# A change to a kernel

A Trainium2 kernel in raw Bass. Each change is traced through the code before it is run; then its result is given, and at the end why.

## The inputs

The reference program's inputs, by name, type and shape:

~~~text
x: float32 [4, 512, 512]
itok_BxS_13_99985: int32 [4, 512]
ctx_2048: float32 [4, 512, 512]
L0_ffn_norm_w: float32 [512]
L0_ffn_gate_w: float32 [32, 512]
L0_ffn_w13: float32 [32, 512, 512]
L0_ffn_w2: float32 [32, 256, 512]
L0_ffn_shared_gate_w: float32 [512, 256]
L0_ffn_shared_up_w: float32 [512, 256]
L0_ffn_shared_down_w: float32 [256, 512]
~~~

## The kernel

This version passes the check below. Parts that the changes do not touch are left out, as marked.

~~~python
from contextlib import ExitStack
import concourse.bass as bass
from concourse import mybir
F32 = mybir.dt.float32
F32R = mybir.dt.float32r
BF16 = mybir.dt.bfloat16
I32 = mybir.dt.int32
U32 = mybir.dt.uint32
ALU = mybir.AluOpType
ACT = mybir.ActivationFunctionType
AX = mybir.AxisListType
P = 128
D = 512
C = D // P
TOKENS = 2048
G = TOKENS // P
E1 = 4
VOCAB = 25000
PER_EXPERT = VOCAB // E1
E2 = 32
K = 4
INNER = 256
CI = INNER // P
CAP = 2 * TOKENS * K // E2
MAX1 = 20
MAX2 = 96
MIN_PAIRS = 8
BACK1 = 7
BACK2 = 3
BACK_ADD = 8
RING = 4
MIN_QUADS = MIN_PAIRS // 2
TILE_BASE = P
STEP_PAIRS1 = MAX1 // 2 + 1
STEP_PAIRS = MAX2 // 2 + 1
STEP_ADDS = (MAX2 + BACK_ADD) // 2 + 1
PAD = P
LN_EPS = 1e-5
RMS_EPS = 1e-6
W_SETS = 3
HL = C + CI
WARM = 24
class Memory:
    pass
class Tile:
    def __init__(self, pair, off):
        self.off = off
        self.n = 2 * pair + off
        self.half = pair + off // 2
        self.par = off % 2
class Slot:
    def __init__(self, quad, off, rel):
        self.rel = rel
        self.n = RING * quad + off
        self.par = off % 2
        self.ring = off % RING
        self.turn = quad + off // RING
def wait(eng, sem, value):
    if isinstance(value, int) and value <= 0:
        return
    eng.wait_ge(sem, value)
def pipeline(eng, pairs, skews, emit, look=lambda pair: None):
    deepest = max(s for _, s in skews)
    first = (deepest + 3) // 2
    for pair in range(first):
        look(pair)
        for b in range(2):
            for part, s in skews:
                if 2 * pair + b - s >= 0:
                    emit(part, Tile(pair, b - s))
    if callable(pairs):
        pairs = pairs()
    with eng.Fori(first, pairs) as pair:
        look(pair)
        for b in range(2):
            for part, s in skews:
                emit(part, Tile(pair, b - s))
    look(pairs)
    for b in range(deepest):
        for part, s in skews:
            if b - s < 0:
                emit(part, Tile(pairs, b - s))
def pipeline4(eng, quads, skews, emit, look=lambda pair: None):
    deepest = max(s for _, s in skews)
    first = (deepest + 2 * RING - 1) // RING
    def body(quad):
        for u in range(RING // 2):
            look(2 * quad + u)
            for b in range(2):
                for part, s in skews:
                    t = Slot(quad, 2 * u + b - s, b - s)
                    if not isinstance(t.n, int) or t.n >= 0:
                        emit(part, t)
    for quad in range(first):
        body(quad)
    with eng.Fori(first, quads) as quad:
        body(quad)
    look(2 * quads)
    for b in range(deepest):
        for part, s in skews:
            if b - s < 0:
                emit(part, Slot(quads, b - s, b - s))
class Chain:
    def __init__(self, eng, sem):
        self.eng, self.sem, self.n = eng, sem, 0
    def __call__(self, ins):
        self.n += 1
        ins.then_inc(self.sem, 1)
        self.eng.wait_ge(self.sem, self.n)
def tensors(nc, m, top):
    sb = m.sb
    m.ident = sb("ident", [P, P], F32, top)
    m.before = sb("before", [P, P], F32, top)
    m.ones = sb("ones", [P, P], F32, top)
    m.ones_b = sb("ones_b", [P, P], BF16, top)
    m.before_b = sb("before_b", [P, P], BF16, top)
    m.iota_row = sb("iota_row", [P, P], F32, top)
    m.part_id = sb("part_id", [P, 1], F32, top)
    m.pad_row = sb("pad_row", [P, 1], F32, top)
    m.minus_half = sb("minus_half", [P, 2], F32, top)
    m.tokcol = sb("tokcol", [P, G], F32, top)
    m.normw = sb("normw", [P, D], F32, top)
    m.ghl = sb("ghl", [P, C, 2 * E2], F32R, top)
    m.gather1 = sb("gather1", [P, MAX1], I32, top)
    m.scatter1 = sb("scatter1", [P, MAX1], I32, top)
    m.tab1 = sb("tab1", [1, 2, STEP_PAIRS1], I32, top)
    m.gather2 = sb("gather2", [P, MAX2 + RING], I32, top)
    m.scatter2 = sb("scatter2", [P, MAX2], I32, top)
    m.weight2 = sb("weight2", [P, MAX2], F32, top)
    m.tab2 = sb("tab2", [1, 4, STEP_ADDS], I32, top)
    m.topw = sb("topw", [P, G, K], F32, top)
    m.last_part = sb("last_part", [P, P], F32, top)
    m.wh_s = sb("wh_s", [P, HL, D], F32R, top)
    m.wl_s = sb("wl_s", [P, HL, D], F32R, top)
    m.both = sb("both", [P, (RING + 1) * D], F32, top)
    m.tokens = m.both[:, 0:RING * D].rearrange("p (b n) -> p b n", b=RING)
def number_of_pairs(eng, entry, most):
    return eng.value_load(entry, min_val=0, max_val=most // 2 - MIN_PAIRS) + MIN_PAIRS
def number_of_quads(eng, entry):
    return eng.value_load(entry, min_val=0, max_val=MAX2 // RING - MIN_QUADS) + MIN_QUADS
def pack(dve, k, packed, entries, back, base, pairs):
    two = entries.rearrange("p (q b) -> p b q", b=2)
    digit = lambda i: two[:, i % 2, i // 2:i // 2 + pairs]
    k(dve.tensor_copy(packed, digit(back)))
    for i in range(back - 1, -1, -1):
        k(dve.scalar_tensor_tensor(out=packed, in0=packed, scalar=float(base), in1=digit(i), op0=ALU.mult, op1=ALU.add))
def looked_up(eng, row, back, base, found):
    def look(pair):
        v = eng.value_load(row[:, bass.ds(pair, 1)], min_val=0, max_val=base ** (back + 1) - 1)
        for i in range(back + 1):
            found[i - back] = (v // base ** i) % base
    return look
def semaphores(nc, stack, prefix, names):
    return {n: stack.enter_context(nc.semaphore(prefix + n)) for n in names}
def three_products(pe, acc, left_hi, left_lo, right_hi, right_lo, start, stop):
    pe.matmul(acc, left_hi, right_hi, start=start, stop=False)
    pe.matmul(acc, left_hi, right_lo, start=False, stop=False)
    return pe.matmul(acc, left_lo, right_hi, start=False, stop=stop)
def keep_busy(pe, m, acc, times):
    for _ in range(times):
        pe.matmul(acc[:, 0:P], m.ones_b[:], m.before_b[:], start=True, stop=True)
def build(nc, m):
    with ExitStack() as top:
        m.sb = lambda name, shape, dt, stack: stack.enter_context(nc.sbuf_tensor(name, shape, dt))
        tensors(nc, m, top)
        m.s = {n: top.enter_context(nc.semaphore(n)) for n in (
            "consts", "chain0", "chain1", "ctx_hi", "ctx_split", "gate_hi", "gate_split", "counted",
            "onehot", "table", "tid_loaded", "norm_loaded", "gate_loaded", "sh_loaded", "sh_hi", "prefix", "zero_pad",
            "ctx_loaded0", "ctx_loaded1", "ctx_loaded2", "ctx_loaded3", "carried", "sh_lo", "listed", "ranked", "counts", "stored",
            "rows0", "rows1", "rows2", "rows3")}
        m.carry = lambda eng: eng.sem_inc(m.s["carried"], 1)
        with ExitStack() as st:
            m.cth = m.sb("cth", [P, E1, C, D], F32R, st)
            m.ctl = m.sb("ctl", [P, E1, C, D], F32R, st)
            context(nc, m)
        with ExitStack() as st:
            m.wh = m.sb("wh", [P, W_SETS, HL, D], F32R, st)
            m.wl = m.sb("wl", [P, W_SETS, HL, D], F32R, st)
            m.raw = m.sb("raw", [P, 2, HL, D], F32, st)
            shared_routing_and_experts(nc, m)
def context(nc, m):
    with ExitStack() as st:
        def sb(name, shape, dt=F32):
            return m.sb(name, shape, dt, st)
        def ps(name, shape):
            return st.enter_context(nc.psum_tensor(name, shape, F32))
        s = semaphores(nc, st, "c_", (
            "gx0", "gx1", "xr", "stat1", "mv1", "var1", "rstd1", "h", "t1",  "t1hi", "t1lo", "g1", "sil", "a",
            "bias1", "t2", "t2hi", "t2lo", "g2", "x1", "stat2", "mv2", "var2", "rstd2", "affine", "x2", "hn", "base",  "hb0", "hb1", "gi", "si"))
        gx, hbs = (s["gx0"], s["gx1"]), (s["hb0"], s["hb1"])
        KEPT = 8
        xg = m.tokens[:, 0:2]
        xr = sb("c_xr", [P, KEPT, D])
        h = sb("c_h", [P, 2, D])
        halves = sb("c_halves", [P, 4, 2, C, P], F32R)
        hth, htl, ath, atl = (halves[:, i] for i in range(4))
        a = sb("c_a", [P, 2, D])
        x1 = sb("c_x1", [P, 2, D])
        x2 = m.tokens[:, 2:4]
        hb = sb("c_hb", [P, 2, 2, D])
        stat = sb("c_stat", [P, 2, 2, 6])
        mv = sb("c_mv", [P, 2, 2, 2])
        rs1 = sb("c_rs1", [P, 2, 3])
        rs2 = sb("c_rs2", [P, 2, 4])
        affine = sb("c_affine", [P, 2, 3])
        gidx = sb("c_gidx", [P, 2], I32)
        sidx = sb("c_sidx", [P, 2], I32)
        ps_t1, ps_t2, ps_z = (ps(n, [P, D]) for n in ("ps_t1", "ps_t2", "ps_z"))
        ps_y = [ps(f"ps_y{i}", [P, D]) for i in range(2)]
        ps_prefix, ps_table = (ps(n, [P, D]) for n in ("ps_prefix", "ps_table"))
        ps_cnt, ps_rank = ps_prefix[:, 0:E1], ps_prefix[:, E1:E1 + G * E1]
        ps_list = ps_table[:, 0:MAX1]
        SHARED = 6
        STATIC = 12
        craw = sb("craw", [P, E1, C, D])
        sraw = sb("sraw", [P, HL, D])
        graw = sb("graw", [P, C, E2])
        zeros = m.both[:, RING * D:]
        tidi = sb("tidi", [P, G], I32)
        tidf = sb("tidf", [P, G])
        M = sb("M1", [P, G, E1], BF16)
        reach = sb("reach1", [P, E1 + 1, G])
        slots = sb("slots1", [P, G, E1])
        row = sb("row1", [P, 8, E1])
        rowi = sb("row1i", [P, E1], I32)
        sel = sb("sel1", [P, 4, G])
        seli = sb("sel1i", [P, 3, G], I32)
        hot = halves[:].rearrange("p i b c n -> p (i b c n)")[:, 0:G * (P + MAX1)].rearrange("p (g n) -> p g n", g=G)
        tabf = sb("tab1f", [P, 3, MAX1])
        cmp = sb("cmp1", [1, MAX1 + 1, E1])
        tbf = sb("tb1f", [1, 2, BACK1 + MAX1 + 1])
        block = st.enter_context(nc.Block())
        def moving(n):
            return not isinstance(n, int) or n >= STATIC
        def piece(n):
            return slice(2 * (n - SHARED), 2 * (n - SHARED) + 2)
        @block.sync
        def _(sp):
            sp.dma_start(tidi[:], m.tid).then_inc(m.s["tid_loaded"], 16)
            for e in range(E1):
                sp.dma_start(craw[:, e], m.ctx_w[e]).then_inc(m.s[f"ctx_loaded{e}"], 16)
                if e == 0:
                    sp.dma_start(graw[:], m.gate_w).then_inc(m.s["gate_loaded"], 16)
            for q in gx:
                sp.wait_ge(q, 16)
            sp.dma_start(m.normw[:], m.norm_w.to_broadcast([P, D])).then_inc(m.s["norm_loaded"], 16)
            sp.dma_start(sraw[:, 0:C, 0:INNER], m.sg.rearrange("(c p) n -> p c n", p=P)).then_inc(m.s["sh_loaded"], 16)
            sp.dma_start(sraw[:, 0:C, INNER:D], m.su.rearrange("(c p) n -> p c n", p=P)).then_inc(m.s["sh_loaded"], 16)
            sp.dma_start(sraw[:, C:HL, :], m.sd.rearrange("(c p) n -> p c n", p=P)).then_inc(m.s["sh_loaded"], 16)
            sp.wait_ge(m.s["consts"], 2)
            sp.dma_start(m.out[TOKENS:TOKENS + PAD, :], zeros).then_inc(m.s["zero_pad"], 16)
            sp.wait_ge(m.s["zero_pad"], 16)
            sp.wait_ge(s["hb0"], 16 * 8)
            sp.wait_ge(s["hb1"], 16 * 8)
            for i in range(RING):
                if i == 2:
                    sp.wait_ge(m.s["stored"], 1)
                sp.dma_start(m.tokens[:, i], m.hb_dram[i * P:(i + 1) * P, 0:D]).then_inc(m.s[f"rows{i}"], 16)
        @block.gpsimd
        def _(pool):
            k = Chain(pool, m.s["chain0"])
            k(nc.gpsimd.memset(m.ones[:], 1.0))
            nc.gpsimd.memset(m.ones_b[:], 1.0)
            nc.gpsimd.affine_select(out=m.ident[:], in_=m.ones[:], compare_op=ALU.is_equal, fill=0.0, base=0,
                                    pattern=[[-1, P]], channel_multiplier=1)
            k(nc.gpsimd.affine_select(out=m.before[:], in_=m.ones[:], compare_op=ALU.is_gt, fill=0.0, base=0,
                                      pattern=[[1, P]], channel_multiplier=-1))
            nc.gpsimd.tensor_copy(m.before_b[:], m.before[:])
            nc.gpsimd.iota(m.iota_row[:], pattern=[[1, P]], base=0, channel_multiplier=0,
                           allow_small_or_imprecise_dtypes=True)
            nc.gpsimd.iota(m.tokcol[:], pattern=[[P, G]], base=1, channel_multiplier=1,
                           allow_small_or_imprecise_dtypes=True)
            nc.gpsimd.iota(m.pad_row[:], pattern=[[0, 1]], base=TOKENS + 1, channel_multiplier=1,
                           allow_small_or_imprecise_dtypes=True).then_inc(m.s["consts"], 1)
            nc.gpsimd.iota(m.part_id[:], pattern=[[0, 1]], base=0, channel_multiplier=1,
                           allow_small_or_imprecise_dtypes=True)
            nc.gpsimd.affine_select(out=m.last_part[:], in_=m.ones[:], compare_op=ALU.is_equal, fill=0.0, base=1 - P,
                                    pattern=[[0, P]], channel_multiplier=1)
            nc.gpsimd.memset(m.minus_half[:], -0.5)
            k(nc.gpsimd.memset(zeros, 0.0))
            pool.sem_inc(m.s["consts"], 1)
            def pairs():
                pool.wait_ge(m.s["listed"], 2)
                return number_of_pairs(pool, m.tab1[0:1, 1, 0:1], MAX1)
            def emit(part, t):
                if part == "gather":
                    wait(pool, s["xr"], t.n - 1)
                    wait(pool, s["h"], t.n - 1)
                    wait(pool, gx[t.par], 16 * t.half)
                    if moving(t.n):
                        pool.wait_ge(s["gi"], t.n - STATIC + 1)
                        rows = gidx[:, t.par:t.par + 1]
                    else:
                        wait(pool, m.s["listed"], 1)
                        rows = m.gather1[:, t.n:t.n + 1]
                    m.carry(pool)
                    pool.indirect_dma_start(xg[:, t.par], None, m.x, bass.IndirectOffsetOnAxis(ap=rows, axis=0)).then_inc(gx[t.par], 16)
                elif part == "rstd1":
                    pool.wait_ge(s["mv1"], t.n + 1)
                    wait(pool, s["h"], t.n - 1)
                    m.carry(pool)
                    nc.gpsimd.tensor_scalar(rs1[:, t.par, 0:1], mv[:, 0, t.par, 1:2], 1.0, LN_EPS, ALU.mult, ALU.add).then_inc(s["var1"], 1)
                    pool.wait_ge(s["var1"], t.n + 1)
                    nc.gpsimd.tensor_tensor(rs1[:, t.par, 1:2], rs1[:, t.par, 0:1], m.minus_half[:, 0:1], ALU.pow).then_inc(s["rstd1"], 1)
                    pool.wait_ge(s["rstd1"], t.n + 1)
                    m.carry(pool)
                    nc.gpsimd.tensor_scalar(rs1[:, t.par, 2:3], mv[:, 0, t.par, 0:1], rs1[:, t.par, 1:2], -1.0,
                                            ALU.mult, ALU.mult).then_inc(s["bias1"], 1)
                elif part == "rstd2":
                    pool.wait_ge(s["mv2"], t.n + 1)
                    wait(pool, s["x2"], t.n - 1)
                    m.carry(pool)
                    var = mv[:, 1, t.par, 1:2]
                    nc.gpsimd.tensor_scalar(rs2[:, t.par, 0:1], var, 1.0, LN_EPS, ALU.mult, ALU.add)
                    nc.gpsimd.tensor_scalar(rs2[:, t.par, 1:2], var, 1.0 + RMS_EPS, RMS_EPS * LN_EPS, ALU.mult, ALU.add).then_inc(s["var2"], 1)
                    pool.wait_ge(s["var2"], t.n + 1)
                    nc.gpsimd.tensor_tensor(rs2[:, t.par, 2:4], rs2[:, t.par, 0:2], m.minus_half[:], ALU.pow).then_inc(s["rstd2"], 1)
                    pool.wait_ge(s["rstd2"], t.n + 1)
                    m.carry(pool)
                    nc.gpsimd.tensor_scalar(affine[:, t.par, 0:1], rs2[:, t.par, 2:3], 1.0, None, ALU.add)
                    nc.gpsimd.tensor_scalar(affine[:, t.par, 1:3], rs2[:, t.par, 2:4], mv[:, 1, t.par, 0:1], -1.0,
                                            ALU.mult, ALU.mult).then_inc(s["affine"], 1)
                elif part == "scatter":
                    wait(pool, hbs[t.par], 16 * t.half)
                    pool.wait_ge(s["si"], t.n + 1)
                    pool.wait_ge(s["hn"], t.n + 1)
                    pool.wait_ge(s["base"], t.n + 1)
                    m.carry(pool)
                    pool.indirect_dma_start(m.hb_dram, bass.IndirectOffsetOnAxis(ap=sidx[:, t.par:t.par + 1], axis=0),
                                            hb[:, t.par].rearrange("p a n -> p (a n)"), None,
                                            bounds_check=TOKENS - 1, oob_is_err=False).then_inc(hbs[t.par], 16)
            pipeline(pool, pairs, [("scatter", 10), ("rstd1", 2), ("rstd2", 7), ("gather", 0)], emit)
            m.carry(pool)
            count = number_of_pairs(pool, m.tab1[0:1, 1, 0:1], MAX1)
            for q in hbs:
                pool.wait_ge(q, 16 * count)
            pool.sem_inc(m.s["stored"], 1)
        @block.tensor
        def _(pe):
            pe.wait_ge(m.s["consts"], 1)
            pe.wait_ge(m.s["counted"], 1)
            for g in range(G):
                mm = pe.matmul(ps_cnt, m.ones_b[:], M[:, g, :], start=(g == 0), stop=(g == G - 1))
            mm.then_inc(m.s["counts"], 1)
            pe.matmul(ps_rank, m.before_b[:], M[:].rearrange("p g e -> p (g e)"), start=True, stop=False, skip_group_check=True)
            for g in range(1, G):
                mm = pe.matmul(ps_rank[:, g * E1:], m.ones_b[:], M[:, 0:G - g].rearrange("p g e -> p (g e)"), start=False,
                               stop=(g == G - 1), skip_group_check=True)
            mm.then_inc(m.s["ranked"], 1)
            for i in range(G):
                pe.wait_ge(m.s["onehot"], i // C + 1)
                mm = pe.matmul(ps_list, hot[:, i, 0:P], hot[:, i, P:P + MAX1], start=(i == 0), stop=(i == G - 1))
            mm.then_inc(m.s["table"], 1)
            pe.wait_ge(m.s["listed"], 2)
            pairs = number_of_pairs(pe, m.tab1[0:1, 1, 0:1], MAX1)
            expert = {}
            def turn(dst, src):
                for c in range(C):
                    mm = pe.transpose(dst[:, c * P:(c + 1) * P], src[:, c * P:(c + 1) * P], m.ident[:])
                return mm
            def product(dst, hi, lo, t):
                e = bass.ds(expert[t.off], 1)
                for c in range(C):
                    mm = three_products(pe, dst[:], hi[:, t.par, c], lo[:, t.par, c], m.cth[:, e, c, :], m.ctl[:, e, c, :],
                                        c == 0, c == C - 1)
                return mm
            def emit(part, t):
                if part == "t1":
                    if isinstance(t.n, int) and t.n <= 1:
                        pe.wait_ge(s["mv1"], 1)
                        keep_busy(pe, m, ps_z, WARM)
                    pe.wait_ge(s["h"], t.n + 1)
                    wait(pe, s["t1lo"], t.n)
                    turn(ps_t1, h[:, t.par]).then_inc(s["t1"], 1)
                elif part == "g1":
                    pe.wait_ge(m.s["ctx_split"], expert[t.off] + 1)
                    pe.wait_ge(s["t1lo"], t.n + 1)
                    wait(pe, s["a"], t.n)
                    product(ps_z, hth, htl, t).then_inc(s["g1"], 1)
                elif part == "t2":
                    pe.wait_ge(s["a"], t.n + 1)
                    wait(pe, s["t2lo"], t.n)
                    turn(ps_t2, a[:, t.par]).then_inc(s["t2"], 1)
                elif part == "g2":
                    pe.wait_ge(s["t2lo"], t.n + 1)
                    wait(pe, s["x1"], t.n - 1)
                    product(ps_y[t.par], ath, atl, t).then_inc(s["g2"], 1)
            pipeline(pe, pairs, [("t1", 3), ("t2", 5), ("g1", 4), ("g2", 6)], emit,
                     looked_up(pe, m.tab1[0:1, 0, :], BACK1, E1, expert))
            pe.wait_ge(m.s["stored"], 1)
            keep_busy(pe, m, ps_z, WARM)
        @block.scalar
        def _(act):
            def high(e):
                act.wait_ge(m.s[f"ctx_loaded{e}"], 16)
                nc.scalar.activation(m.cth[:, e], craw[:, e], ACT.Copy).then_inc(m.s["ctx_hi"], 1)
            act.wait_ge(m.s["consts"], 2)
            nc.scalar.activation(a[:, 0, 0:2], m.minus_half[:], ACT.Silu)
            high(0)
            act.wait_ge(m.s["gate_loaded"], 16)
            nc.scalar.activation(m.ghl[:, :, 0:E2], graw[:], ACT.Copy).then_inc(m.s["gate_hi"], 1)
            high(1)
            high(2)
            act.wait_ge(m.s["listed"], 2)
            pairs = number_of_pairs(act, m.tab1[0:1, 1, 0:1], MAX1)
            def emit(part, t):
                if part == "weights":
                    if isinstance(t.n, int):
                        if t.n == 2:
                            high(3)
                        if SHARED <= t.n < SHARED + HL // 2:
                            wait(act, m.s["sh_loaded"], 48)
                            nc.scalar.activation(m.wh_s[:, piece(t.n)], sraw[:, piece(t.n)], ACT.Copy).then_inc(m.s["sh_hi"], 1)
                elif part == "keep":
                    act.wait_ge(gx[t.par], 16 * (t.half + 1))
                    wait(act, s["x1"], t.n - KEPT + 1)
                    kept = xr[:, bass.ds(t.n % KEPT, 1), :]
                    nc.scalar.activation(kept, xg[:, t.par:t.par + 1, :], ACT.Copy).then_inc(s["xr"], 1)
                elif part == "silu":
                    act.wait_ge(s["g1"], t.n + 1)
                    wait(act, s["t2"], t.n - 1)
                    nc.scalar.activation(a[:, t.par], ps_z[:], ACT.Silu).then_inc(s["sil"], 1)
                elif part == "t1hi":
                    act.wait_ge(s["t1"], t.n + 1)
                    wait(act, s["g1"], t.n - 1)
                    nc.scalar.activation(hth[:, t.par].rearrange("p c n -> p (c n)"), ps_t1[:], ACT.Copy).then_inc(s["t1hi"], 1)
                elif part == "t2hi":
                    act.wait_ge(s["t2"], t.n + 1)
                    wait(act, s["g2"], t.n - 1)
                    nc.scalar.activation(ath[:, t.par].rearrange("p c n -> p (c n)"), ps_t2[:], ACT.Copy).then_inc(s["t2hi"], 1)
                elif part == "h":
                    act.wait_ge(s["bias1"], t.n + 1)
                    act.wait_ge(gx[t.par], 16 * (t.half + 1))
                    wait(act, s["t1"], t.n - 1)
                    nc.scalar.activation(h[:, t.par], xg[:, t.par], ACT.Identity, bias=rs1[:, t.par, 2:3],
                                         scale=rs1[:, t.par, 1:2]).then_inc(s["h"], 1)
                elif part == "x2":
                    act.wait_ge(s["affine"], t.n + 1)
                    wait(act, s["hn"], t.n - 1)
                    nc.scalar.activation(x2[:, t.par], x1[:, t.par], ACT.Identity, bias=affine[:, t.par, 2:3],
                                         scale=rs2[:, t.par, 3:4]).then_inc(s["x2"], 1)
                elif part == "base":
                    act.wait_ge(s["affine"], t.n + 1)
                    wait(act, hbs[t.par], 16 * t.half)
                    nc.scalar.activation(hb[:, t.par, 1], x1[:, t.par], ACT.Identity, bias=affine[:, t.par, 1:2],
                                         scale=affine[:, t.par, 0:1]).then_inc(s["base"], 1)
            pipeline(act, pairs, [("base", 9), ("x2", 8), ("t1hi", 3), ("t2hi", 5), ("keep", 2), ("weights", 0), ("h", 2), ("silu", 4)], emit)
        @block.vector
        def _(dve):
            k = Chain(dve, m.s["chain1"])
            def low(e):
                dve.wait_ge(m.s["ctx_hi"], e + 1)
                dve.tensor_tensor(m.ctl[:, e], craw[:, e], m.cth[:, e].bitcast(F32), ALU.subtract).then_inc(m.s["ctx_split"], 1)
# ... lines 454 to 482 left out
            def column(ap, n):
                return ap.rearrange("p (g o) -> p g o", o=1).to_broadcast([P, ap.shape[1], n])
# ... lines 485 to 511 left out
            pairs = number_of_pairs(dve, m.tab1[0:1, 1, 0:1], MAX1)
            def emit(part, t):
                if part == "third":
                    if isinstance(t.n, int) and t.n == 3:
                        low(2)
                elif part == "weights":
                    if isinstance(t.n, int):
                        if t.n == 4:
                            low(3)
                        if SHARED <= t.n < SHARED + HL // 2:
                            dve.wait_ge(m.s["sh_hi"], t.n - SHARED + 1)
                            dve.tensor_tensor(m.wl_s[:, piece(t.n)], sraw[:, piece(t.n)], m.wh_s[:, piece(t.n)].bitcast(F32),
                                              ALU.subtract).then_inc(m.s["sh_lo"], 1)
                elif part == "stats1":
                    dve.wait_ge(gx[t.par], 16 * (t.half + 1))
                    dve.bn_stats(stat[:, 0, t.par, :], xg[:, t.par]).then_inc(s["stat1"], 1)
                    dve.wait_ge(s["stat1"], t.n + 1)
                    m.carry(dve)
                    dve.bn_aggr(mv[:, 0, t.par, :], stat[:, 0, t.par, :]).then_inc(s["mv1"], 1)
                elif part == "index":
                    if moving(t.n):
                        dve.wait_ge(gx[t.par], 16 * t.half)
                        m.carry(dve)
                        dve.tensor_copy(gidx[:, t.par:t.par + 1], m.gather1[:, bass.ds(t.n, 1)]).then_inc(s["gi"], 1)
                elif part == "rows":
                    wait(dve, hbs[t.par], 16 * t.half)
                    m.carry(dve)
                    dve.tensor_copy(sidx[:, t.par:t.par + 1], m.scatter1[:, bass.ds(t.n, 1)]).then_inc(s["si"], 1)
                elif part == "a":
                    dve.wait_ge(s["sil"], t.n + 1)
                    dve.tensor_tensor(a[:, t.par], a[:, t.par], ps_z[:], ALU.mult).then_inc(s["a"], 1)
                elif part == "t1lo":
                    dve.wait_ge(s["t1hi"], t.n + 1)
                    dve.tensor_tensor(htl[:, t.par].rearrange("p c n -> p (c n)"), ps_t1[:],
                                      hth[:, t.par].rearrange("p c n -> p (c n)").bitcast(F32), ALU.subtract).then_inc(s["t1lo"], 1)
                elif part == "t2lo":
                    dve.wait_ge(s["t2hi"], t.n + 1)
                    dve.tensor_tensor(atl[:, t.par].rearrange("p c n -> p (c n)"), ps_t2[:],
                                      ath[:, t.par].rearrange("p c n -> p (c n)").bitcast(F32), ALU.subtract).then_inc(s["t2lo"], 1)
                elif part == "x1":
                    dve.wait_ge(s["g2"], t.n + 1)
                    dve.wait_ge(s["xr"], t.n + 1)
                    wait(dve, s["base"], t.n - 1)
                    kept = xr[:, bass.ds(t.n % KEPT, 1), :]
                    dve.tensor_tensor(x1[:, t.par:t.par + 1, :], kept, ps_y[t.par][:].rearrange("p (o n) -> p o n", o=1),
                                      ALU.add).then_inc(s["x1"], 1)
                    dve.wait_ge(s["x1"], t.n + 1)
                    dve.bn_stats(stat[:, 1, t.par, :], x1[:, t.par]).then_inc(s["stat2"], 1)
                    dve.wait_ge(s["stat2"], t.n + 1)
                    m.carry(dve)
                    dve.bn_aggr(mv[:, 1, t.par, :], stat[:, 1, t.par, :]).then_inc(s["mv2"], 1)
                elif part == "hn":
                    dve.wait_ge(s["x2"], t.n + 1)
                    if isinstance(t.n, int) and t.n == 0:
                        dve.wait_ge(m.s["norm_loaded"], 16)
                    wait(dve, hbs[t.par], 16 * t.half)
                    dve.tensor_tensor(hb[:, t.par, 0], x2[:, t.par], m.normw[:], ALU.mult).then_inc(s["hn"], 1)
            pipeline(dve, pairs, [("stats1", 2), ("index", 0), ("third", 0), ("x1", 7), ("t1lo", 3), ("t2lo", 5), ("rows", 9), ("hn", 9), ("weights", 0), ("a", 4)], emit)
def hots_of(i):
    done = lambda n: min(G, (3 * n) // 2)
    return range(done(i - 2), done(i - 1)) if i >= 2 else range(0)
def shared_routing_and_experts(nc, m):
    with ExitStack() as st:
        def sb(name, shape, dt=F32):
            return m.sb(name, shape, dt, st)
        def ps(name, shape):
            return st.enter_context(nc.psum_tensor(name, shape, F32))
# ... lines 579 to 583 left out
        LOAN = HL * D // (2 * C * P)
        PIECES = HL // 2
        TILED, TURNED = 12, 14
# ... lines 587 to 603 left out
        M = sb("r_m", [P, G, E2], BF16)
# ... lines 605 to 616 left out
        seli = m.normw[:, 0:3 * G * K].bitcast(I32).rearrange("p (r g k) -> p r g k", r=3, g=G)
        slotval = m.normw[:, 3 * G * K:6 * G * K].rearrange("p (g k v) -> p g k v", g=G, k=K)
        whi = sb("r_whi", [P, G, K], F32R)
        tbf = both[0:1, 0:12 * STEP_ADDS].rearrange("p (r n) -> p r n", r=6)
        e = semaphores(nc, st, "e_", (
            "gx0", "gx1", "gx2", "gx3", "gi", "si", "add0", "add1", "add2", "add3", "t1", "t1hi", "t1lo", "g1", "sil", "a", "t2", "t2hi", "t2lo", "g2",
            "y", "listed", "hi_rows_a", "hi_rows_b", "hi_rows_c", "lo_rows_a", "lo_rows_b", "lo_rows_c"))
        e_gx, e_add = (e["gx0"], e["gx1"], e["gx2"], e["gx3"]), (e["add0"], e["add1"], e["add2"], e["add3"])
        e_xg = xg
        e_y = [ranked, chosen[:, 0:D], chosen[:, D:2 * D], m.normw[:]]
        gidx = sb("e_gidx", [P, RING], I32)
        sidx = sb("e_sidx", [P, RING], I32)
        e_xth, e_xtl = xth[:, 0], xtl[:, 0]
        hn_rows = m.hb_dram.rearrange("t (a n) -> (t a) n", a=2)
        ROWS = {"rows_a": slice(0, 2), "rows_b": slice(2, 4), "rows_c": slice(4, 6)}
        ps_t = [ps(f"sps_t{i}", [P, D]) for i in range(2)]
        ps_gu = [ps(f"sps_gu{i}", [P, D]) for i in range(2)]
        ps_y, ps_table, ps_rank, ps_cols = (ps(n, [P, D]) for n in ("sps_y", "sps_table", "sps_rank", "sps_cols"))
        turned = (ps_t[0], ps_t[1], ps_y, ps_rank)
        logit = [b[:, 0:2 * E2].rearrange("p (j e) -> p j e", j=2) for b in (ps_table, ps_cols)]
        ps_r = ps_table[:, 0:3 * MAX2]
        ps_cnt = ps_cols[:, 0:E2]
        ps_e, ps_first = (ps_cols[0:1, E2 + i * P:E2 + (i + 1) * P] for i in range(2))
        ps_over = ps_cols[:, E2 + 2 * P:E2 + 3 * P]
        ps_last = ps_cols[:, E2 + 3 * P:E2 + 3 * P + MAX2]
        e_t1, e_t2, e_py = (ps_cols, ps_rank), ps_table, ps_t
        block = st.enter_context(nc.Block())
        def halves(q):
            if q >= LOAN:
                return xth[:, q - LOAN], xtl[:, q - LOAN]
            part = slice(q * 2 * C * P, (q + 1) * 2 * C * P)
            return [w[:, W_SETS - 1].rearrange("p r n -> p (r n)")[:, part].rearrange("p (j c n) -> p j c n", j=2, c=C)
                    for w in (m.wh, m.wl)]
        def turned_hi(i):
            return halves(i // 2)[0][:, i % 2]
        def turned_lo(i):
            return halves(i // 2)[1][:, i % 2]
        def piece(n):
            return n // PIECES, slice(2 * (n % PIECES), 2 * (n % PIECES) + 2)
        @block.sync
        def _(sp):
            for i in range(RING, G):
                wait(sp, s["t1"], i - RING + 1)
                sp.dma_start(xg[:, i % RING], m.hb_dram[i * P:(i + 1) * P, 0:D]).then_inc(gx[i % RING], 16)
            for x in range(2):
                sp.dma_start(m.raw[:, x], m.experts_w[x]).then_inc(raw[x], 16)
            for i in range(RING):
                rows = slice(i * TOKENS // RING, (i + 1) * TOKENS // RING)
                sp.dma_start(m.out[rows, :], m.hb_dram[rows, D:2 * D]).then_inc(s["base"], 16)
            sp.wait_ge(s["w_lo"], PIECES)
            sp.dma_start(m.raw[:, 0], m.experts_w[2]).then_inc(raw[0], 16)
            sp.wait_ge(s["base"], 16 * RING)
            sp.wait_ge(s["w_lo"], 2 * PIECES)
            def load(n, par):
                ex = bass.ds(n, 1)
                sp.dma_start(m.raw[:, par], m.experts_w[ex].rearrange("o p r n -> p (o r) n")).then_inc(raw[par], 16)
            load(W_SETS, 1)
            sp.wait_ge(e["lo_rows_c"], W_SETS)
            load(W_SETS + 1, 0)
            with sp.Fori(2, E2 // 2 - 1) as q:
                sp.wait_ge(e["lo_rows_c"], 2 * q)
                load(2 * q + 1, 1)
                sp.wait_ge(e["lo_rows_c"], 2 * q + 1)
                load(2 * q + 2, 0)
            sp.wait_ge(e["lo_rows_c"], E2 - 2)
            load(E2 - 1, 1)
            sp.wait_ge(raw[0], 16 * (E2 // 2))
            sp.wait_ge(raw[1], 16 * (E2 // 2))
        @block.gpsimd
        def _(pool):
            pool.wait_ge(s["base"], 16 * RING)
            def first_rows(n):
                pool.indirect_dma_start(e_xg[:, n], None, hn_rows, bass.IndirectOffsetOnAxis(ap=m.gather2[:, n:n + 1], axis=0)
                                        ).then_inc(e_gx[n], 16)
            for i in range(G):
                pool.wait_ge(s["y"], i + 1)
                wait(pool, sums[i % 2], 16 * (i // 2))
                pool.dma_start(m.out[i * P:(i + 1) * P, :], y[:, i % 2], accum_op=ALU.add).then_inc(sums[i % 2], 16)
                if i == G - 3:
                    pool.wait_ge(e["listed"], 1)
                    first_rows(0)
                    first_rows(1)
            for n in range(2):
                pool.wait_ge(sums[n], 16 * (G // 2))
                first_rows(2 + n)
            quads = number_of_quads(pool, m.tab2[0:1, 2, 0:1])
            first = {}
            def look(pair, rel=-BACK_ADD):
                v = pool.value_load(m.tab2[0:1, 3, bass.ds(pair, 1)], min_val=RING * TILE_BASE + RING, max_val=TILE_BASE * TILE_BASE - 1)
                first[rel], first[rel + 1] = v % TILE_BASE, v // TILE_BASE
            def emit(part, t):
                if part == "gather":
                    if isinstance(t.n, int) and t.n < RING:
                        return
                    wait(pool, e["t1"], t.n - RING + 1)
                    pool.wait_ge(e["gi"], t.n - RING + 1)
                    m.carry(pool)
                    pool.indirect_dma_start(e_xg[:, t.ring], None, hn_rows, bass.IndirectOffsetOnAxis(ap=gidx[:, t.ring:t.ring + 1], axis=0)
                                            ).then_inc(e_gx[t.ring], 16)
                elif part == "add":
                    pool.wait_ge(e["si"], t.n + 1)
                    pool.wait_ge(e["y"], t.n + 1)
                    if isinstance(t.n, int):
                        for q in range(t.n):
                            pool.wait_ge(e_add[q % RING], 16 * (q // RING + 1))
                    else:
                        if t.rel > 1 - BACK_ADD and t.par == 0:
                            look(2 * quads + (t.rel + BACK_ADD) // 2, t.rel)
                        for q in range(RING):
                            pool.wait_ge(e_add[q], 16 * ((first[t.rel] + (RING - 1 - q)) // RING))
                    m.carry(pool)
                    pool.indirect_dma_start(m.out, bass.IndirectOffsetOnAxis(ap=sidx[:, t.ring:t.ring + 1], axis=0), e_y[t.ring], None,
                                            compute_op=ALU.add).then_inc(e_add[t.ring], 16)
            pipeline4(pool, quads, [("gather", 0), ("add", BACK_ADD)], emit, look)
            for q in e_add:
                pool.wait_ge(q, 16 * quads)
            m.carry(pool)
        @block.tensor
        def _(pe):
            def turn(dst, src, n):
                for c in range(n):
                    mm = pe.transpose(dst[:, c * P:(c + 1) * P], src[:, c * P:(c + 1) * P], m.ident[:])
                return mm
            def logits(q):
                pe.wait_ge(s["t1lo"], 2 * q + 2)
                wait(pe, s["lrow"], q - 1)
                hi, lo = halves(q)
                acc = ps_gu[q % 2][0:E2, 0:2 * P].rearrange("p (j n) -> p j n", j=2)
                for c in range(C):
                    mm = three_products(pe, acc, m.ghl[:, c, 0:E2], m.ghl[:, c, E2:], hi[:, :, c], lo[:, :, c], c == 0, c == C - 1)
                mm.then_inc(s["logits"], 1)
            def back(q):
                pe.wait_ge(s["lrow"], q + 1)
                wait(pe, s["shifted"], q - 1)
                for j in range(2):
                    mm = pe.transpose(logit[q % 2][:, j], lraw[:, q % 2, j * P:(j + 1) * P], m.ident[0:E2, 0:E2])
                mm.then_inc(s["back"], 1)
            for q in range(G // 2):
                for i in (2 * q, 2 * q + 1):
                    pe.wait_ge(gx[i % RING], 16 * (i // RING + 1))
                    wait(pe, s["t1lo"], i - RING + 1)
                    turn(turned[i % RING], xg[:, i % RING], C).then_inc(s["t1"], 1)
                if q >= 1:
                    logits(q - 1)
                if q >= 2:
                    back(q - 2)
            logits(G // 2 - 1)
            back(G // 2 - 2)
            back(G // 2 - 1)
            def g1(i):
                wait(pe, s["a"], i - 1)
                for c in range(C):
                    mm = three_products(pe, ps_gu[i % 2][:], turned_hi(i)[:, c], turned_lo(i)[:, c], m.wh_s[:, c], m.wl_s[:, c],
                                        c == 0, c == C - 1)
                mm.then_inc(s["g1"], 1)
            def t2(i):
                pe.wait_ge(s["a"], i + 1)
                wait(pe, s["t2lo"], i - 1)
                turn(ps_t[i % 2], a[:, i % 2], CI).then_inc(s["t2"], 1)
            def g2(i):
                pe.wait_ge(s["t2lo"], i + 1)
                wait(pe, s["y"], i)
                for c in range(CI):
                    mm = three_products(pe, ps_y[:], ath[:, i % 2, c], atl[:, i % 2, c], m.wh_s[:, C + c], m.wl_s[:, C + c],
                                        c == 0, c == CI - 1)
                mm.then_inc(s["g2"], 1)
            def table(g):
                for i in range(K):
                    pe.wait_ge(s["hot"], g * K + i + 1)
                    pe.matmul(ps_r, hot[:, g % 2 * K + i, 0:P], hot[:, g % 2 * K + i, P:], start=(g == 0 and i == 0),
                              stop=(g == G - 1 and i == K - 1)).then_inc(s["table"], 1)
            g1(0)
            g1(1)
            pe.wait_ge(s["marked"], 1)
            for g in range(G):
                mm = pe.matmul(ps_cnt, m.ones_b[:], M[:, g, :], start=(g == 0), stop=(g == G - 1))
            mm.then_inc(s["counted"], 1)
            pe.matmul(ps_rank[:], m.before_b[:], M[:].rearrange("p g e -> p (g e)"), start=True, stop=False, skip_group_check=True)
            for g in range(1, G):
                mm = pe.matmul(ps_rank[:, g * E2:], m.ones_b[:], M[:, 0:G - g].rearrange("p g e -> p (g e)"), start=False,
                               stop=(g == G - 1), skip_group_check=True)
            mm.then_inc(s["ranked"], 1)
            t2(0)
            for i in range(2, G + 2):
                if i < G:
                    g1(i)
                if i <= G:
                    t2(i - 1)
                for g in hots_of(i - 2):
                    table(g)
                if i == TILED:
                    pe.wait_ge(s["tile_col"], 1)
                    pe.matmul(ps_e, cols[:, 0:1], m.ident[:], start=True, stop=True)
                    pe.matmul(ps_first, cols[:, 1:2], m.ident[:], start=True, stop=True)
                    pe.matmul(ps_over, over_col, m.ident[:], start=True, stop=True).then_inc(s["tile_row"], 1)
                if i == TURNED + 1:
                    pe.wait_ge(s["slots"], 1)
                    pe.matmul(ps_last, m.last_part[:], tabf[:, 1, :], start=True, stop=True).then_inc(s["last_row"], 1)
                g2(i - 2)
            pe.wait_ge(e["listed"], 1)
            pe.wait_ge(s["w_lo"], 2 * PIECES)
            keep_busy(pe, m, e_t1[0], WARM)
            quads = number_of_quads(pe, m.tab2[0:1, 2, 0:1])
            expert = {}
            def emit(part, t):
                if part == "t1":
                    pe.wait_ge(e_gx[t.ring], 16 * (t.turn + 1))
                    wait(pe, e["t1lo"], t.n - 1)
                    turn(e_t1[t.par], e_xg[:, t.ring], C).then_inc(e["t1"], 1)
                elif part == "g1":
                    w = bass.ds(expert[t.rel] % W_SETS, 1)
                    pe.wait_ge(e["lo_rows_b"], expert[t.rel] + 1)
                    pe.wait_ge(e["t1lo"], t.n + 1)
                    wait(pe, e["a"], t.n - 1)
                    for c in range(C):
                        mm = three_products(pe, ps_gu[t.par][:], e_xth[:, t.par, c], e_xtl[:, t.par, c], m.wh[:, w, c, :], m.wl[:, w, c, :],
                                            c == 0, c == C - 1)
                    mm.then_inc(e["g1"], 1)
                elif part == "t2":
                    pe.wait_ge(e["a"], t.n + 1)
                    wait(pe, e["t2lo"], t.n)
                    turn(e_t2, a[:, t.par], CI).then_inc(e["t2"], 1)
                elif part == "g2":
                    w = bass.ds(expert[t.rel] % W_SETS, 1)
                    pe.wait_ge(e["lo_rows_c"], expert[t.rel] + 1)
                    pe.wait_ge(e["t2lo"], t.n + 1)
                    wait(pe, e["y"], t.n - 1)
                    for c in range(CI):
                        mm = three_products(pe, e_py[t.par][:], ath[:, t.par, c], atl[:, t.par, c], m.wh[:, w, C + c, :],
                                            m.wl[:, w, C + c, :], c == 0, c == CI - 1)
                    mm.then_inc(e["g2"], 1)
            pipeline4(pe, quads, [("t1", 0), ("g1", 1), ("t2", 2), ("g2", 3)], emit, looked_up(pe, m.tab2[0:1, 0, :], BACK2, E2, expert))
        @block.scalar
        def _(act):
# ... lines 851 to 883 left out
            act.wait_ge(e["listed"], 1)
            quads = number_of_quads(act, m.tab2[0:1, 2, 0:1])
            for part in ROWS:
                act.sem_inc(e["hi_" + part], W_SETS - 1)
            split = {}
            def emit(part, t):
                if part == "silu":
                    act.wait_ge(e["g1"], t.n + 1)
                    wait(act, e["t2"], t.n - 1)
                    nc.scalar.activation(a[:, t.par], ps_gu[t.par][:, 0:INNER], ACT.Silu).then_inc(e["sil"], 1)
                elif part == "t1hi":
                    act.wait_ge(e["t1"], t.n + 1)
                    wait(act, e["g1"], t.n - 1)
                    nc.scalar.activation(e_xth[:, t.par].rearrange("p c n -> p (c n)"), e_t1[t.par][:], ACT.Copy).then_inc(e["t1hi"], 1)
                elif part == "t2hi":
                    act.wait_ge(e["t2"], t.n + 1)
                    wait(act, e["g2"], t.n - 1)
                    nc.scalar.activation(ath[:, t.par].rearrange("p c n -> p (c n)"), e_t2[:, 0:INNER], ACT.Copy).then_inc(e["t2hi"], 1)
                elif part == "y":
                    act.wait_ge(e["g2"], t.n + 1)
                    wait(act, e_add[t.ring], 16 * t.turn)
                    nc.scalar.activation(e_y[t.ring], e_py[t.par][:], ACT.Copy, scale=m.weight2[:, bass.ds(t.n, 1)]).then_inc(e["y"], 1)
                elif part == "third":
                    if isinstance(t.n, int) and t.n < len(ROWS):
                        third = list(ROWS)[t.n]
                        act.wait_ge(raw[0], 32)
                        nc.scalar.activation(m.wh[:, W_SETS - 1, ROWS[third], :], m.raw[:, 0, ROWS[third], :], ACT.Copy
                                             ).then_inc(e["hi_" + third], 1)
                elif part in ROWS:
                    x = split[t.rel]
                    with act.If(x > 0):
                        act.wait_ge(raw[0], 16 * (x // 2 + 1))
                        act.wait_ge(raw[1], 16 * ((x + 1) // 2))
                        wait(act, e["g2" if part == "rows_c" else "g1"], t.n)
                        nc.scalar.activation(m.wh[:, bass.ds(x % W_SETS, 1), ROWS[part], :], m.raw[:, bass.ds(x % 2, 1), ROWS[part], :],
                                             ACT.Copy).then_inc(e["hi_" + part], 1)
            pipeline4(act, quads, [("y", 4), ("t1hi", 0), ("rows_c", 3), ("rows_a", 1), ("silu", 1), ("t2hi", 2), ("rows_b", 2), ("third", 0)], emit,
                     looked_up(act, m.tab2[0:1, 1, :], BACK2, E2, split))
        @block.vector
        def _(dve):
            k_ = Chain(dve, s["chain"])
            def over_tokens(ap):
                return ap.to_broadcast([P, G, E2])
# ... lines 927 to 950 left out
            def low_a(i):
                dve.wait_ge(s["sil"], i + 1)
                dve.tensor_tensor(a[:, i % 2], a[:, i % 2], ps_gu[i % 2][:, INNER:D], ALU.mult).then_inc(s["a"], 1)
            def t2lo(i):
                dve.wait_ge(s["t2hi"], i + 1)
                dve.tensor_tensor(atl[:, i % 2].rearrange("p c n -> p (c n)"), ps_t[i % 2][:, 0:INNER],
                                  ath[:, i % 2].rearrange("p c n -> p (c n)").bitcast(F32), ALU.subtract).then_inc(s["t2lo"], 1)
            def low_piece(n):
                x, rows = piece(n)
                dve.wait_ge(s["w_hi"], n + 1)
                dve.tensor_tensor(m.wl[:, x, rows], m.raw[:, x, rows], m.wh[:, x, rows].bitcast(F32), ALU.subtract).then_inc(s["w_lo"], 1)
# ... lines 962 to 1014 left out
            for i in range(2, TURNED):
# ... lines 1016 to 1021 left out
                if i == TILED - 3:
                    k_(dve.tensor_scalar(some[:, 0, :], row[:, 4, :], float(BACK2), m.part_id[:, 0:1], ALU.add, ALU.is_le))
                    dve.tensor_reduce(cols[:, 0:1], some[:, 0, :], AX.X, ALU.add)
                    dve.tensor_scalar(some[:, 1, :], row[:, 4, :], float(BACK_ADD), m.part_id[:, 0:1], ALU.add, ALU.is_le)
                    k_(dve.tensor_scalar(row[:, 6, :], row[:, 5, :], float(CAP // P), None, ALU.add))
                    dve.tensor_tensor(some[:, 1, :], some[:, 1, :], row[:, 4, :], ALU.mult)
# ... lines 1028 to 1034 left out
                if i == TILED:
# ... lines 1036 to 1048 left out
                    k_(dve.tensor_copy(m.tab2[:, 0:2, 0:STEP_PAIRS], tbf[:, 2:4, 0:STEP_PAIRS]))
                    pair = tbf[:, 4, :].rearrange("p (q b) -> p b q", b=2)
                    k_(dve.scalar_tensor_tensor(out=tbf[:, 5, 0:STEP_ADDS], in0=pair[:, 1], scalar=float(TILE_BASE), in1=pair[:, 0],
                                                op0=ALU.mult, op1=ALU.add))
                    k_(dve.tensor_copy(m.tab2[:, 3, :], tbf[:, 5, 0:STEP_ADDS]))
# ... lines 1054 to 1076 left out
            t2lo(G - 1)
            quads = number_of_quads(dve, m.tab2[0:1, 2, 0:1])
            for part in ROWS:
                dve.sem_inc(e["lo_" + part], W_SETS - 1)
            split = {}
            def emit(part, t):
                if part == "index":
                    wait(dve, e_gx[t.ring], 16 * t.turn)
                    m.carry(dve)
                    dve.tensor_copy(gidx[:, t.ring:t.ring + 1], m.gather2[:, bass.ds(t.n, 1)]).then_inc(e["gi"], 1)
                elif part == "rows":
                    wait(dve, e_add[t.ring], 16 * t.turn)
                    m.carry(dve)
                    dve.tensor_copy(sidx[:, t.ring:t.ring + 1], m.scatter2[:, bass.ds(t.n, 1)]).then_inc(e["si"], 1)
                elif part == "a":
                    dve.wait_ge(e["sil"], t.n + 1)
                    dve.tensor_tensor(a[:, t.par], a[:, t.par], ps_gu[t.par][:, INNER:D], ALU.mult).then_inc(e["a"], 1)
                elif part == "t1lo":
                    dve.wait_ge(e["t1hi"], t.n + 1)
                    dve.tensor_tensor(e_xtl[:, t.par].rearrange("p c n -> p (c n)"), e_t1[t.par][:],
                                      e_xth[:, t.par].rearrange("p c n -> p (c n)").bitcast(F32), ALU.subtract).then_inc(e["t1lo"], 1)
                elif part == "t2lo":
                    dve.wait_ge(e["t2hi"], t.n + 1)
                    dve.tensor_tensor(atl[:, t.par].rearrange("p c n -> p (c n)"), e_t2[:, 0:INNER],
                                      ath[:, t.par].rearrange("p c n -> p (c n)").bitcast(F32), ALU.subtract).then_inc(e["t2lo"], 1)
                elif part == "third":
                    if isinstance(t.n, int) and t.n < len(ROWS):
                        third = list(ROWS)[t.n]
                        dve.wait_ge(e["hi_" + third], W_SETS)
                        dve.tensor_tensor(m.wl[:, W_SETS - 1, ROWS[third], :], m.raw[:, 0, ROWS[third], :],
                                          m.wh[:, W_SETS - 1, ROWS[third], :].bitcast(F32), ALU.subtract).then_inc(e["lo_" + third], 1)
                elif part in ROWS:
                    x = split[t.rel]
                    w = bass.ds(x % W_SETS, 1)
                    with dve.If(x > 0):
                        dve.wait_ge(e["hi_" + part], x + 1)
                        dve.tensor_tensor(m.wl[:, w, ROWS[part], :], m.raw[:, bass.ds(x % 2, 1), ROWS[part], :],
                                          m.wh[:, w, ROWS[part], :].bitcast(F32), ALU.subtract).then_inc(e["lo_" + part], 1)
            pipeline4(dve, quads, [("index", -RING), ("t1lo", 0), ("rows", 4), ("rows_c", 3), ("rows_a", 1), ("a", 1), ("t2lo", 2), ("rows_b", 2), ("third", 0)], emit,
                     looked_up(dve, m.tab2[0:1, 1, :], BACK2, E2, split))
def kernel(x, itok_BxS_13_99985, ctx_2048, L0_ffn_norm_w, L0_ffn_gate_w, L0_ffn_w13, L0_ffn_w2,
# ... lines 1118 to 1128 left out
    given = {n: nc.dram_tensor(n, a.shape, mybir.dt.from_np(a.dtype), kind="ExternalInput").ap() for n, a in arrays.items()}
# ... lines 1130 to 1134 left out
    m.out = nc.dram_tensor("out", (TOKENS + PAD, D), F32, kind="ExternalOutput").ap()
    m.hb_dram = nc.dram_tensor("hb_dram", (TOKENS, 2 * D), F32, kind="Internal").ap()
# ... lines 1137 to 1140 left out
~~~

## The check

Each version is built for the chip and then run in the instruction-level simulator with its race detector on. The run must end, and the outputs must be finite and agree with the reference within bounds. A version can fail by a data race, a semaphore race, a deadlock, NaN or inf, wrong values, a read of memory that it has not written, or a refusal by the build. The simulator fills memory that was never written with NaN and refuses most reads of bytes that still belong to an earlier tile.

## Change 1, to the kernel above

~~~diff
--- before.py
+++ after.py
@@ -250,8 +250,8 @@
             sp.wait_ge(m.s["consts"], 2)
             sp.dma_start(m.out[TOKENS:TOKENS + PAD, :], zeros).then_inc(m.s["zero_pad"], 16)
             sp.wait_ge(m.s["zero_pad"], 16)
-            sp.wait_ge(s["hb0"], 16 * 8)
-            sp.wait_ge(s["hb1"], 16 * 8)
+            sp.wait_ge(s["hb0"], 16 * 1)
+            sp.wait_ge(s["hb1"], 16 * 1)
             for i in range(RING):
                 if i == 2:
                     sp.wait_ge(m.s["stored"], 1)
~~~

### Trace

1. The diff has one hunk, in the sync program of `context`. Two waits fall from `16 * 8` to `16 * 1`: `sp.wait_ge(s["hb0"], ...)` and `sp.wait_ge(s["hb1"], ...)`. They stand before the loads of `m.tokens[:, i]` from `m.hb_dram[i * P:(i + 1) * P, 0:D]`, which increment `rows0` to `rows3`. Buffers touched are `m.tokens` slots 0..3 and `hb_dram` rows 0..511, first half. No shape or increment changes.

2. Who increments `hb0` and `hb1`? Only the scatters: `.then_inc(hbs[t.par], 16)`. Tile n adds 16 to parity n % 2. `hb0 >= 16` means tile 0's scatter has landed, and `hb1 >= 16` means tile 1's has. Formerly 128 on each meant tiles 14 and 15. There are at least `MIN_PAIRS = 8` pairs and at most 10, so 16 to 20 tiles.

3. Could the lower values make a semaphore race or a hang? The scatter of tile 2 first does `wait(pool, hbs[t.par], 16 * t.half)` = 16, so only tile 0's increments can bring `hb0` to 16. Likewise tile 1 for `hb1`. The threshold is a full DMA count, as the Trainium skill's DMA page requires, and it is reached sooner than before. Neither failure arises here.

4. What do the loads with i = 0 and 1 write? `xg = m.tokens[:, 0:2]`, so `m.tokens[:, 0]` is `xg[:, 0]` and `m.tokens[:, 1]` is `xg[:, 1]`, the gather ring of the context stage. The `stored` wait comes only at `i == 2`, so it covers slots 2 and 3 (the `x2` buffers) and not these.

5. Where is the pool program when tile 1's scatter is issued? The order per trip is scatter (skew 10), rstd1 (2), rstd2 (7), gather (0).
 - Trip 10: scatter 0, rstd1 of 8, rstd2 of 3, gather 10 into `xg[:, 0]`.
 - Trip 11: scatter 1, rstd1 of 9, rstd2 of 4, gather 11 into `xg[:, 1]`.
 - Trip 12: scatter 2, then gather 12 into `xg[:, 0]`.
 - Trip 14: gather 14 into `xg[:, 0]`, and gather 15 in trip 15 into `xg[:, 1]`.
 All of gathers 11 to 15 are issued after scatter 1.

6. Is any of them ordered against the sync loads? Scatter 1 waits for `hn >= 2`, `base >= 2` and `si >= 2`. Scalar emits base 1 in its trip 10, before h of tile 8. Vector emits hn 1 in trip 10, after stats1 of tile 8. So what sync learns reaches about tile 8 or 9 of the `xg` readers. Gather 10 is issued before scatter 1. The `keep` and `h` reads of tile 10 come in scalar trip 12.

7. Does a later pool wait hold the gathers back until sync is done? Gather 12 waits `xr >= 11`, `h >= 11`, `gx0 >= 96` and `gi >= 1`. None is raised by sync. Nor does sync wait for `gx` beyond the early 16. Thus the sync write of `xg[:, 0]` and gather 12's write of the same bytes have no ordering edge either way. Tile 10's and tile 12's `bn_stats`, `keep` and `h` reads are open to the same write.

8. Did the old value close this? Scatter 15 is in trip 25 and needs base 15 and hn 15, both in trip 24. By then tile 19, the last possible, had its `h`, `keep` and `stats1` in trip 21, earlier in the scalar and vector programs. So 8 covered every user of `xg` for up to 20 tiles, and 1 does not.

9. Is the DRAM source ready? Rows 0..255 belong to tokens of all four experts, while tiles 0 and 1 hold at most 256 slots of the list. The scatter addresses come from `scatter1`, whose making is partly in lines left out. The scatters of tiles 2 onward go to `m.hb_dram` with no wait between them and the sync read. Rows not yet scattered would bring unwritten NaN bytes into the load. That depends on the routing and on timing, and it is itself another unordered pair on `hb_dram`.

10. Slots 2 and 3 still wait for `stored`, which pool raises after `hb >= 16 * count`, so these close.

11. Weighing: the write of `xg[:, 0]` and `xg[:, 1]` by sync against gathers 11 to 15 and their readers is unordered on every schedule, since at least 16 tiles always run. Stale or NaN rows from `hb_dram` follow as a consequence and rank second. The forecast is a data race on the shared token ring.

Verdict before the run: it fails with a data race (chance of passing: 2 in 100).

### Result

The version produced NaN or inf.

~~~text
NonfiniteError: hb_dram has 60928 nan elements, 92.96875%
~~~

## Why change 1 failed

Another version passed the same check. Against the failing version:

~~~diff
--- before.py
+++ after.py
@@ -80,7 +80,7 @@
         for part, s in skews:
             if b - s < 0:
                 emit(part, Tile(pairs, b - s))
-def pipeline4(eng, quads, skews, emit, look=lambda pair: None):
+def pipeline4(eng, quads, skews, emit, look=lambda pair: None, look_at_end=None):
     deepest = max(s for _, s in skews)
     first = (deepest + 2 * RING - 1) // RING
     def body(quad):
@@ -95,7 +95,7 @@
         body(quad)
     with eng.Fori(first, quads) as quad:
         body(quad)
-    look(2 * quads)
+    (look_at_end or look)(2 * quads)
     for b in range(deepest):
         for part, s in skews:
             if b - s < 0:
@@ -250,11 +250,8 @@
             sp.wait_ge(m.s["consts"], 2)
             sp.dma_start(m.out[TOKENS:TOKENS + PAD, :], zeros).then_inc(m.s["zero_pad"], 16)
             sp.wait_ge(m.s["zero_pad"], 16)
-            sp.wait_ge(s["hb0"], 16 * 1)
-            sp.wait_ge(s["hb1"], 16 * 1)
+            sp.wait_ge(m.s["stored"], 1)
             for i in range(RING):
-                if i == 2:
-                    sp.wait_ge(m.s["stored"], 1)
                 sp.dma_start(m.tokens[:, i], m.hb_dram[i * P:(i + 1) * P, 0:D]).then_inc(m.s[f"rows{i}"], 16)
         @block.gpsimd
         def _(pool):
@@ -704,6 +701,9 @@
             def look(pair, rel=-BACK_ADD):
                 v = pool.value_load(m.tab2[0:1, 3, bass.ds(pair, 1)], min_val=RING * TILE_BASE + RING, max_val=TILE_BASE * TILE_BASE - 1)
                 first[rel], first[rel + 1] = v % TILE_BASE, v // TILE_BASE
+            def look_at_end(pair):
+                for i in range(BACK_ADD // 2):
+                    look(pair + i, 2 * i - BACK_ADD)
             def emit(part, t):
                 if part == "gather":
                     if isinstance(t.n, int) and t.n < RING:
@@ -720,14 +720,12 @@
                         for q in range(t.n):
                             pool.wait_ge(e_add[q % RING], 16 * (q // RING + 1))
                     else:
-                        if t.rel > 1 - BACK_ADD and t.par == 0:
-                            look(2 * quads + (t.rel + BACK_ADD) // 2, t.rel)
-                        for q in range(RING):
+                        for q in [(t.ring + i) % RING for i in range(RING)]:
                             pool.wait_ge(e_add[q], 16 * ((first[t.rel] + (RING - 1 - q)) // RING))
                     m.carry(pool)
                     pool.indirect_dma_start(m.out, bass.IndirectOffsetOnAxis(ap=sidx[:, t.ring:t.ring + 1], axis=0), e_y[t.ring], None,
                                             compute_op=ALU.add).then_inc(e_add[t.ring], 16)
-            pipeline4(pool, quads, [("gather", 0), ("add", BACK_ADD)], emit, look)
+            pipeline4(pool, quads, [("gather", 0), ("add", BACK_ADD)], emit, look, look_at_end)
             for q in e_add:
                 pool.wait_ge(q, 16 * quads)
             m.carry(pool)
~~~

The count gives the size of the read: 60928 is 92.96875% of 65536, which is 128 × 512, one load of `m.hb_dram[i * P:(i + 1) * P, 0:D]`. 60928 / 512 = 119, so 119 of its 128 rows were unwritten and 9 had been scattered. The message does not name the index; likely it is `i` = 0 or 1, since `i == 2` still waits for `stored`.

`hb0` and `hb1` at 16 prove only that tiles 0 and 1 landed, at most 256 slots whose rows are chosen by `sidx`. `hb_dram` is `kind="Internal"`, and these scatters are its only printed writers. The load then reads consecutive token rows that later tiles must still write. The check's rule that unwritten memory holds NaN turns this into the message.

The repair puts `sp.wait_ge(m.s["stored"], 1)` before all four loads. Pool raises `stored` only after `pool.wait_ge(q, 16 * count)` on both semaphores, so every scatter has landed. That cures the fault; the other hunks touch only `pipeline4` and the add waits of the later stage.

The deciding rule comes from the code: a count of tiles does not say which token rows are written. A chip would be harmed too (not run): the DMA page gives order only through the full completion count, so the load would take whatever bytes `hb_dram` held.

The trace in hindsight. Step 11 went wrong. Step 9 had the mechanism, "Rows not yet scattered would bring unwritten NaN bytes", but set it aside as dependent "on the routing and on timing", and step 11 called it a consequence ranking second. It is independent of the `xg` overlap: the NaN is in the source read. As far as the scatters go, the load is released once those of tiles 0 and 1 have landed. Two tiles can cover rows 0 to 255 only if all 256 of their slots are exactly those tokens, while the routing spreads tokens over `E1 = 4` experts. The message names `hb_dram`, the source of the load, and not the token ring.

Step 8 judged the old value only by the users of `xg`. It did not ask about source rows: 128 on each semaphore covers tiles 0 to 15, while up to 20 may run. That version passed, so the rows read were evidently there for the test's routing.

The `xg` overlap of steps 5 to 7 stands in the code, but no run reported it. Gathers 16 to 19, where they run, are exposed as well. The passing version lacks this fault, because `stored` follows all scatters.

To carry over. When a wait on an indirect scatter is lowered before a contiguous read of its DRAM target, check whether the scatters counted have written every row read, and rank that read separately from any overlap at its destination.
